# Attention stacks: both batch parities in one tensor per layer on partition halves, score and shifted-score matmuls on row tiles at partitions 0 and 64 and interleaved, with the clearing code removed

A Trainium2 kernel in raw Bass, reviewed for correctness before it was run.

## The reference

~~~python
import numpy as np
import jax
import jax.numpy as jnp
def _softmax(x, axis=-1):
    return jax.nn.softmax(x, axis=axis)
def _gelu(x):
    return jax.nn.gelu(x, approximate=True)
def _silu(x):
    return jax.nn.silu(x)
def _sigmoid(x):
    return jax.nn.sigmoid(x)
def _layernorm(x, axis=-1, eps=1e-05):
    m = jnp.mean(x, axis=axis, keepdims=True)
    v = jnp.var(x, axis=axis, keepdims=True)
    return (x - m) / jnp.sqrt(v + eps)
def _scatter_add(tgt, idx, src, axis=0):
    return tgt.at[idx].add(src)
def _segment_sum(src, seg, n):
    return jax.ops.segment_sum(src, seg, n)
kernel_name = 'mk_seq_preln_d2_jaxref_r8_5a2305'
def setup_inputs(seed: int=0):
    np.random.seed(seed)
    _w = jnp.asarray
    def _L0_attn_setup():
        import jax, jax.numpy as jnp
        import numpy as np
        NUM_HEADS = 16
        LAMBDA = 0.1
        HADAMARD_SCALE = 0.05
        ROPE_BASE = 10000.0
        def _rope(t):
            hd = t.shape[-1]
            S = t.shape[2]
            half = hd // 2
            inv_freq = 1.0 / ROPE_BASE ** (jnp.arange(half, dtype=jnp.float32) / half)
            ang = jnp.arange(S, dtype=jnp.float32)[:, None] * inv_freq[None, :]
            cos = jnp.cos(ang).astype(t.dtype)
            sin = jnp.sin(ang).astype(t.dtype)
            t1, t2 = (t[..., :half], t[..., half:])
            return jnp.concatenate([t1 * cos - t2 * sin, t2 * cos + t1 * sin], axis=-1)
        def _rotate_half(t):
            half = t.shape[-1] // 2
            return jnp.concatenate([-t[..., half:], t[..., :half]], axis=-1)
        key = jax.random.key(seed)
        ks = jax.random.split(key, 6)
        B, S, D = (2, 256, 128)
        scale = 1.0 / np.sqrt(D).astype(np.float32)
        x = jax.random.normal(ks[0], (B, S, D), jnp.float32)
        Wq = jax.random.normal(ks[1], (D, D), jnp.float32) * scale
        Wk = jax.random.normal(ks[2], (D, D), jnp.float32) * scale
        Wv = jax.random.normal(ks[3], (D, D), jnp.float32) * scale
        Wo = jax.random.normal(ks[4], (D, D), jnp.float32) * scale
        gate_w = jax.random.normal(ks[5], (D // NUM_HEADS,), jnp.float32) * 0.01
        return {'x': x, 'Wq': Wq, 'Wk': Wk, 'Wv': Wv, 'Wo': Wo, 'gate_w': gate_w}
    _L0_attn_in = _L0_attn_setup()
    def _L0_ffn_setup():
        import jax, jax.numpy as jnp
        import numpy as np
        HIDDEN = 128
        INTER = 512
        key = jax.random.key(seed)
        k1, k2, k3, k4, k5 = jax.random.split(key, 5)
        hidden_states = jax.random.normal(k1, (4, 256, HIDDEN), dtype=jnp.float32)
        W1 = jax.random.normal(k2, (HIDDEN, INTER), dtype=jnp.float32) * (1.0 / np.sqrt(HIDDEN))
        b1 = jax.random.normal(k3, (INTER,), dtype=jnp.float32) * 0.02
        W2 = jax.random.normal(k4, (INTER, HIDDEN), dtype=jnp.float32) * (1.0 / np.sqrt(INTER))
        b2 = jax.random.normal(k5, (HIDDEN,), dtype=jnp.float32) * 0.02
        return {'hidden_states': hidden_states, 'W1': W1, 'b1': b1, 'W2': W2, 'b2': b2}
    _L0_ffn_in = _L0_ffn_setup()
    def _L1_attn_setup():
        import jax, jax.numpy as jnp
        import numpy as np
        import math
        H = 16
        EPS = 1e-05
        key = jax.random.key(seed)
        ks = jax.random.split(key, 4)
        B, T, D = (2, 256, 128)
        s = 1.0 / math.sqrt(D)
        return {'x': jax.random.normal(ks[0], (B, T, D), dtype=jnp.float32), 'ln_g': jnp.ones((D,), jnp.float32), 'ln_b': jnp.zeros((D,), jnp.float32), 'Wq': jax.random.normal(ks[1], (D, D), jnp.float32) * s, 'bq': jnp.zeros((D,), jnp.float32), 'Wk': jax.random.normal(ks[2], (D, D), jnp.float32) * s, 'bk': jnp.zeros((D,), jnp.float32), 'Wv': jax.random.normal(ks[3], (D, D), jnp.float32) * s, 'bv': jnp.zeros((D,), jnp.float32)}
    _L1_attn_in = _L1_attn_setup()
    def _L1_ffn_setup():
        import jax, jax.numpy as jnp
        import numpy as np
        DIM = 128
        HIDDEN = 384
        SCALE = 1.0 / 127.0
        def _dequant(w_int, dtype):
            return w_int.astype(dtype) * jnp.asarray(SCALE, dtype)
        key = jax.random.key(seed)
        k_x, k_g, k_u, k_d = jax.random.split(key, 4)
        x = jax.random.normal(k_x, (4, 256, DIM), dtype=jnp.float32)
        w_gate = jax.random.randint(k_g, (HIDDEN, DIM), -127, 128, dtype=jnp.int32)
        w_up = jax.random.randint(k_u, (HIDDEN, DIM), -127, 128, dtype=jnp.int32)
        w_down = jax.random.randint(k_d, (DIM, HIDDEN), -127, 128, dtype=jnp.int32)
        return {'x': x, 'w_gate': w_gate, 'w_up': w_up, 'w_down': w_down}
    _L1_ffn_in = _L1_ffn_setup()
    _d = {'L0_attn_x': _L0_attn_in['x'], 'L0_attn_Wq': _L0_attn_in['Wq'], 'L0_attn_Wk': _L0_attn_in['Wk'], 'L0_attn_Wv': _L0_attn_in['Wv'], 'L0_attn_Wo': _L0_attn_in['Wo'], 'L0_attn_gate_w': _L0_attn_in['gate_w'], 'L0_ffn_W1': _L0_ffn_in['W1'], 'L0_ffn_b1': _L0_ffn_in['b1'], 'L0_ffn_W2': _L0_ffn_in['W2'], 'L0_ffn_b2': _L0_ffn_in['b2'], 'L1_attn_ln_g': _L1_attn_in['ln_g'], 'L1_attn_ln_b': _L1_attn_in['ln_b'], 'L1_attn_Wq': _L1_attn_in['Wq'], 'L1_attn_bq': _L1_attn_in['bq'], 'L1_attn_Wk': _L1_attn_in['Wk'], 'L1_attn_bk': _L1_attn_in['bk'], 'L1_attn_Wv': _L1_attn_in['Wv'], 'L1_attn_bv': _L1_attn_in['bv'], 'L1_ffn_w_gate': _L1_ffn_in['w_gate'], 'L1_ffn_w_up': _L1_ffn_in['w_up'], 'L1_ffn_w_down': _L1_ffn_in['w_down']}
    _x0 = _d['L0_attn_x']
    _d['L0_attn_x'] = jax.random.normal(jax.random.fold_in(jax.random.key(seed), 1), (8, 256, 128), dtype=_x0.dtype)
    del _x0
    return _d
def reference(L0_attn_x, L0_attn_Wq, L0_attn_Wk, L0_attn_Wv, L0_attn_Wo, L0_attn_gate_w, L0_ffn_W1, L0_ffn_b1, L0_ffn_W2, L0_ffn_b2, L1_attn_ln_g, L1_attn_ln_b, L1_attn_Wq, L1_attn_bq, L1_attn_Wk, L1_attn_bk, L1_attn_Wv, L1_attn_bv, L1_ffn_w_gate, L1_ffn_w_up, L1_ffn_w_down):
    def _L0_attn_ref(x, Wq, Wk, Wv, Wo, gate_w):
        import jax, jax.numpy as jnp
        import numpy as np
        NUM_HEADS = 16
        LAMBDA = 0.1
        HADAMARD_SCALE = 0.05
        ROPE_BASE = 10000.0
        def _rope(t):
            hd = t.shape[-1]
            S = t.shape[2]
            half = hd // 2
            inv_freq = 1.0 / ROPE_BASE ** (jnp.arange(half, dtype=jnp.float32) / half)
            ang = jnp.arange(S, dtype=jnp.float32)[:, None] * inv_freq[None, :]
            cos = jnp.cos(ang).astype(t.dtype)
            sin = jnp.sin(ang).astype(t.dtype)
            t1, t2 = (t[..., :half], t[..., half:])
            return jnp.concatenate([t1 * cos - t2 * sin, t2 * cos + t1 * sin], axis=-1)
        def _rotate_half(t):
            half = t.shape[-1] // 2
            return jnp.concatenate([-t[..., half:], t[..., :half]], axis=-1)
        B, S, D = x.shape
        H = NUM_HEADS
        hd = D // H
        def heads(W):
            return (x @ W.T).reshape(B, S, H, hd).transpose(0, 2, 1, 3)
        Q = _rope(heads(Wq))
        K = _rope(heads(Wk))
        V = heads(Wv)
        causal = jnp.tril(jnp.ones((S, S), dtype=bool))
        inv_sqrt_d = 1.0 / jnp.sqrt(jnp.asarray(hd, x.dtype))
        def attend(q, k):
            s = (jnp.einsum('bhsd,bhtd->bhst', q, k) + LAMBDA * jnp.einsum('bhsd,bhtd->bhst', q * q, k * k)) * inv_sqrt_d
            s = jnp.where(causal, s, jnp.asarray(-1000000000.0, s.dtype))
            a = jax.nn.softmax(s, axis=-1)
            return jnp.einsum('bhst,bhtd->bhsd', a, V)
        out1 = attend(Q, K)
        out2 = attend(_rotate_half(Q), _rotate_half(K))
        out = 0.5 * (out1 + out2) + HADAMARD_SCALE * (out1 * out2) * gate_w
        out = out.transpose(0, 2, 1, 3).reshape(B, S, D)
        return out @ Wo.T
    def _L0_ffn_ref(hidden_states, W1, b1, W2, b2):
        import jax, jax.numpy as jnp
        import numpy as np
        HIDDEN = 128
        INTER = 512
        h = jax.nn.relu(jnp.einsum('bsh,hi->bsi', hidden_states, W1) + b1)
        return jnp.einsum('bsi,ih->bsh', h, W2) + b2
    def _L1_attn_ref(x, ln_g, ln_b, Wq, bq, Wk, bk, Wv, bv):
        import jax, jax.numpy as jnp
        import numpy as np
        import math
        H = 16
        EPS = 1e-05
        B, T, D = x.shape
        mu = jnp.mean(x, axis=-1, keepdims=True)
        var = jnp.mean(jnp.square(x - mu), axis=-1, keepdims=True)
        xn = (x - mu) * jax.lax.rsqrt(var + EPS) * ln_g + ln_b
        q = (xn @ Wq + bq).reshape(B, T, H, D // H)
        k = (xn @ Wk + bk).reshape(B, T, H, D // H)
        v = (xn @ Wv + bv).reshape(B, T, H, D // H)
        scale = 1.0 / math.sqrt(D // H)
        attn = jnp.einsum('bnhd,bmhd->bnmh', q, k) * scale
        w = jax.nn.softmax(attn, axis=2)
        y = jnp.einsum('bnmh,bmhd->bnhd', w, v).reshape(B, T, D)
        return y
    def _L1_ffn_ref(x, w_gate, w_up, w_down):
        import jax, jax.numpy as jnp
        import numpy as np
        DIM = 128
        HIDDEN = 384
        SCALE = 1.0 / 127.0
        def _dequant(w_int, dtype):
            return w_int.astype(dtype) * jnp.asarray(SCALE, dtype)
        wg = _dequant(w_gate, x.dtype)
        wu = _dequant(w_up, x.dtype)
        wd = _dequant(w_down, x.dtype)
        gate = jnp.einsum('bsd,hd->bsh', x, wg)
        up = jnp.einsum('bsd,hd->bsh', x, wu)
        h = jax.nn.silu(gate) * up
        return jnp.einsum('bsh,dh->bsd', h, wd)
    x = L0_attn_x
    x = x + _L0_attn_ref(_layernorm(x, axis=-1), L0_attn_Wq, L0_attn_Wk, L0_attn_Wv, L0_attn_Wo, L0_attn_gate_w)
    x = x + _L0_ffn_ref(_layernorm(x, axis=-1), L0_ffn_W1, L0_ffn_b1, L0_ffn_W2, L0_ffn_b2)
    x = x + _L1_attn_ref(_layernorm(x, axis=-1), L1_attn_ln_g, L1_attn_ln_b, L1_attn_Wq, L1_attn_bq, L1_attn_Wk, L1_attn_bk, L1_attn_Wv, L1_attn_bv)
    x = x + _L1_ffn_ref(_layernorm(x, axis=-1), L1_ffn_w_gate, L1_ffn_w_up, L1_ffn_w_down)
    return x
_drawn_inputs = setup_inputs
def setup_inputs(seed=0):
    import zlib
    import numpy as np
    out = dict(_drawn_inputs(seed))
    spreads = {'L1_attn_ln_g': (1.0, 0.2),
     'L1_attn_ln_b': (0.0, 0.1),
     'L1_attn_bq': (0.0, 0.56),
     'L1_attn_bk': (0.0, 2.0),
     'L1_attn_bv': (0.0, 0.1)}
    factors = {'L0_attn_gate_w': 200.0, 'L0_ffn_b1': 3.307}
    for name, (base, spread) in spreads.items():
        noise = np.random.default_rng([zlib.crc32(name.encode()), seed]).standard_normal(out[name].shape)
        drawn = base * np.exp(spread * noise) if base else spread * noise
        out[name] = jnp.asarray(drawn.astype(out[name].dtype))
    for name, factor in factors.items():
        out[name] = (out[name] * factor).astype(out[name].dtype)
    return out
~~~

## The kernel before

This version passed the check below.

Parts that the change does not touch are left out, as marked.

~~~python
from contextlib import ExitStack
import numpy as np
import concourse.bass as bass
from concourse import mybir
ALU = mybir.AluOpType
ACT = mybir.ActivationFunctionType
AX = mybir.AxisListType
F32 = mybir.dt.float32
F16 = mybir.dt.float16
BF16 = mybir.dt.bfloat16
I32 = mybir.dt.int32
U32 = mybir.dt.uint32
P = 128
B, S, D = 8, 256, 128
H, HD = 16, 8
TPB = S // P
INTER = 512
NI = INTER // P
HIDDEN = 384
NG = HIDDEN // P
HC = H // 2
LAM = 0.1
HADAMARD = 0.05
EPS = 1e-5
TWO_ONES = 0x3C003C00
SCALE = 1.0 / 127.0
QSCALE = 1.0 / float(np.sqrt(HD))
MROW = 96
RING = 8
ORDER = tuple((n // B, n % B) for n in range(2 * B))
NPH = len(ORDER)
PV = (6, 10, 14)
EARLY = 4
STEP = ({"oT0": (1, 4), "norm_o": (1, 5), "zg": (1, 6), "z": (1, 7), "zT": (1, 9), "wo": (1, 10), "add_wo": (1, 11),
         "norm1": (1, 12), "xT1": (1, 15), "h0": (2, 1), "relu0": (2, 2), "relu1": (2, 4), "xb": (2, 4), "h1": (2, 5),
         "relu2": (2, 6), "relu3": (2, 7), "fa": (2, 7), "f": (2, 8), "add_f": (2, 9), "bn2": (2, 13), "norm2": (3, 2),
         "xT2": (3, 10), "copy_xT2": (3, 11), "q1": (3, 13), "qk1": (3, 13), "copy_q1": (3, 14), "copy_k1": (3, 14),
# ... lines 38 to 42 left out
BANK = {"oT0": 6, "wo": 7, "xT1": 7, "h0": 7, "h1": 7, "f": 6, "xT2": 6, "qk1": 6,
        "oT1": 6, "xT3": 7, "gu0": 7, "gu1": 7, "gu2": 7, "dn": 6}
STAGE_A = {4: dict(bn=-16, norm=-16, xT=-15, q=-13, k=-13, v=-10, rot_q=-12, rot_k=-11, sq_q=-11, sq_k=-10, hi=-9, lo=-7),
# ... lines 46 to 48 left out
A_BANK = {4: (6, 6, 7, 6), 5: (6, 6, 7, 6), 6: (6, 6, 7, 6), 7: (7, 7, 7, 6)}
LOADS = {(L, b): (L * B + b - 2, "mid") for L in range(2) for b in range(2, B)}
LOADS.update({(1, 0): (4, "late"), (1, 1): (5, "late")})
def phase(i):
    return ORDER[i] if 0 <= i < NPH else (None, None)
def when(L, b):
    return ORDER.index((L, b))
def slot_of(L, name, b):
    off, s = STEP_LAST0[name] if (L, b) == (0, B - 1) and name in STEP_LAST0 else STEP[L][name]
    return H * (when(L, b) + off) + s
def due(L, name, i, s):
    return [b for b in range(B) if slot_of(L, name, b) == H * i + s]
def m1_slot(i):
    return 1 if phase(i - 4)[0] == 1 else 0
def m0_slot(i):
    return 10 if phase(i - 1)[0] == 1 else 9
def last_pv_slot(i):
    return 1 if phase(i - 1)[0] == 1 else 2
def bank_uses():
    uses = []
# ... lines 69 to 72 left out
    for b, a in STAGE_A.items():
        uses += [(a[step], k, (name, b)) for name, step, k in zip(("xT0", "q", "k", "v0"), ("xT", "q", "k", "v"), A_BANK[b])]
    for i in range(NPH):
        uses += [(H * (i - 1) + m0_slot(i - 1), 6 if phase(i - 3)[0] == 1 else 7, ("mr0", i)), (H * i + m1_slot(i), 6, ("mr1", i))]
        L, b = ORDER[i]
        uses += [(slot_of(L, name, b), BANK[name], (name, b)) for name in BANK if name in STEP[L]]
    place, count = {}, [0] * 8
    for _, k, name in sorted(uses):
        count[k] += 1
        place[name] = (k, count[k])
    return place, count
def head_of_slot(s):
    return 2 * (4 * (s // 8) + s % 4) + (s % 8) // 4
def program(nc, x, w0, tab, small, w1, wint, ident, masks, out):
    with ExitStack() as ctx:
        def sb(name, shape, dt=F32):
            return ctx.enter_context(nc.sbuf_tensor(name, shape, dt))
        def sem(name):
            return ctx.enter_context(nc.semaphore(name))
        scr = [nc.dram_tensor("scr0", [B, 2, 4, P, S], F16, kind="Internal").ap(),
               nc.dram_tensor("scr1", [B, 2, 2, P, S], F16, kind="Internal").ap()]
        NS = [4, 2]
        xs = sb("xs", [P, B * TPB, D])
        W0 = sb("W0", [P, 6 * D + INTER + NI * D])
        TAB = sb("TAB", [P, 2, 2 * S])
        SM = sb("SM", [P, 4 * D + NI + 5])
        W1 = sb("W1", [P, 3 * D])
        WI = sb("WI", [P, 3 * HIDDEN], I32)
        IDF = sb("IDF", [P, P])
        MSF = sb("MSF", [P, 2, P])
        JUNK = sb("JUNK", [P, 3, 3, P], BF16)
        WGU = sb("WGU", [P, 2 * HIDDEN], F16)
        WD = sb("WD", [P, NG, D])
# ... lines 106 to 111 left out
        EPSC = sb("EPSC", [P, 3, TPB])
        NMN = sb("NMN", [P, 4, 2, TPB])
        ZO = sb("ZO", [P, 2])
        STAT = sb("STAT", [P, 4, 2, TPB, 6])
        MV = sb("MV", [P, 4, 2, TPB, 2])
        VE = sb("VE", [P, 4, 2, TPB])
        RS = sb("RS", [P, 4, 2, TPB])
        HOLD = sb("HOLD", [P, 8])
        HELD = sb("HELD", [P, H])
        HELN = sb("HELN", [P, 4, 2])
        XN = [[sb(f"XN{n}{p}", [P, TPB, D]) for p in range(2)] for n in range(4)]
        XT = [[sb(f"XT{n}{p}", [P, S]) for p in range(2)] for n in range(3)]
        XHL = [sb(f"XHL{p}", [P, 2, S], F16) for p in range(2)]
        TQ = [sb(f"TQ{p}", [P, 2, 2 * S]) for p in range(2)]
        QR = [sb(f"QR{p}", [P, 2, 2, S]) for p in range(2)]
        PR = [sb(f"PR{p}", [P, 2, 4, S], F16) for p in range(2)]
        QR1 = [sb(f"QR1{p}", [P, 2, S]) for p in range(2)]
        PR1 = [sb(f"PR1{p}", [P, 2, 2, S], F16) for p in range(2)]
        VA = sb("VA", [P, B * TPB, D])
        VP = [sb(f"VP{p}", [P, TPB, H * 32]) for p in range(2)]
        QS = [[sb(f"QS{L}{p}", [P, H, S], F16) for p in range(2)] for L in range(2)]
        KS = [[sb(f"KS{L}{p}", [P, H, S], F16) for p in range(2)] for L in range(2)]
        PB = sb("PB", [P, RING, 2 * S])
        NM = [sb(f"NM{p}", [P, H, 2]) for p in range(2)]
        MT = [[sb(f"MT{p}{c}", [HC, S], F16) for c in range(2)] for p in range(2)]
        OT = [[sb(f"OT{p}{c}", [P, S]) for c in range(2)] for p in range(2)]
        REC = sb("REC", [P, 16, 2])
        Y = sb("Y", [P, TPB * D])
        ZG = sb("ZG", [P, TPB * D])
        Z = sb("Z", [P, TPB * D])
        ZT = sb("ZT", [P, S])
        HR = sb("HR", [P, NI, S])
        TH = [sb(f"TH{j}", [P, S]) for j in range(NG)]
        GA = [sb(f"GA{j}", [P, S]) for j in range(2)]
        HG = sb("HG", [P, NG, S])
        bank = [ctx.enter_context(nc.psum_tensor(f"bank{n}", [P, 512], F32)) for n in range(8)]
        SB_, TB_, VB_ = bank[0:3], bank[3:5], bank[5]
        place, used = bank_uses()
        s_x = [sem(f"x_loaded_{n}") for n in range(4)]
        s_id, s_wqk, s_wv, s_tab = sem("identity_loaded"), sem("w0_qk_loaded"), sem("w0_v_loaded"), sem("rope_tables_loaded")
        s_msf, s_sm, s_w0 = sem("masks_loaded"), sem("small_loaded"), sem("rest_of_w0_loaded")
        s_w1, s_wi = sem("w1_loaded"), sem("wint_loaded")
        s_out = sem("out_stored")
        s_fill = [sem(f"bank{k}_filled") for k in range(8)]
        s_free = [sem(f"bank{k}_emptied") for k in range(8)]
        s_init = [[sem(f"stacks_cleared_{L}{p}") for p in range(2)] for L in range(2)]
        s_ones = [sem("stack_ones_0"), sem("stack_ones_1")]
        s_vz = sem("v_spread_cleared")
        s_v1 = sem("v_spread_ones")
        s_prep = sem("small_prepared")
        s_wprep = sem("weights_prepared")
        s_eps = sem("constants_set")
        s_zo = sem("zero_and_one")
        s_var = [sem(f"variance_{n}") for n in range(4)]
        s_stat = [sem(f"half_stats_{n}") for n in range(4)]
        s_rstd = [sem(f"rstd_{n}") for n in range(4)]
        s_xd = sem("normed_0_first")
        s_xn = [sem(f"normed_{n}") for n in range(4)]
        s_rot = sem("rope_sums")
        s_sq = sem("rope_squares")
        s_hi, s_lo = sem("hi_0"), sem("lo_0")
        s_scr = [[sem(f"scratch_{L}{p}") for p in range(2)] for L in range(2)]
        s_hi1, s_lo1 = sem("hi_1"), sem("lo_1")
        s_st = [[[sem(f"stack_{L}{p}{c}") for c in range(2)] for p in range(2)] for L in range(2)]
        s_s, s_mx = sem("scores"), sem("maxima")
        s_mi = [sem(f"maxima_in_{c}") for c in range(2)]
        s_t, s_e, s_cut = sem("shifted_scores"), sem("probs"), sem("probs_masked")
        s_vp, s_pv, s_o = sem("v_spread"), sem("pv_groups"), sem("o_evacuated")
        s_rec = [sem(f"o_reciprocals_{L}") for L in range(2)]
        s_zg, s_z, s_zt = sem("gate_part"), sem("gated"), sem("gatedT")
# ... lines 182 to 187 left out
        def filled(name, b):
            k, n = place[name, b]
            return s_fill[k], n
        def emptied(name, b):
            k, n = place[name, b]
            return s_free[k], n
        def empties(name, b):
            return s_free[place[name, b][0]], 1
        def psum(name, b):
            return bank[place[name, b][0]]
        def xt_(b):
            return xs[:, b * TPB:(b + 1) * TPB, :]
        def va_(b):
            return VA[:, b * TPB:(b + 1) * TPB, :]
        def halves(t):
            return t[:, 0:S].rearrange("q (t d) -> q t d", t=TPB)
        def upper(t):
            return t[:, S:2 * S].rearrange("q (t d) -> q t d", t=TPB)
        def row(r):
            return r.rearrange("q (o d) -> q o d", o=1).to_broadcast([P, TPB, D])
        @block.sync
        def _(sp):
            x_tiles = x.rearrange("b (t p) d -> p (b t) d", p=P)
            def load_x(n, lo, hi):
                sp.dma_start(xs[:, lo * TPB:hi * TPB], x_tiles[:, lo * TPB:hi * TPB]).then_inc(s_x[n], 16)
            load_x(0, 0, 1)
            sp.dma_start(IDF[:, :], ident).then_inc(s_id, 16)
            sp.dma_start(W0[:, 0:4 * D], w0[:, 0:4 * D]).then_inc(s_wqk, 16)
            load_x(1, 1, 2)
            sp.dma_start(TAB[:, :, :], tab).then_inc(s_tab, 16)
            sp.dma_start(W0[:, 4 * D:5 * D], w0[:, 4 * D:5 * D]).then_inc(s_wv, 16)
            load_x(2, 2, 4)
            sp.dma_start(MSF[:, :, :], masks).then_inc(s_msf, 16)
            load_x(3, 4, 8)
            sp.dma_start(SM[:, :], small).then_inc(s_sm, 16)
            sp.dma_start(W0[:, 5 * D:], w0[:, 5 * D:]).then_inc(s_w0, 16)
            sp.dma_start(W1[:, :], w1).then_inc(s_w1, 16)
            sp.dma_start(WI[:, :], wint).then_inc(s_wi, 16)
            def load_stack(L, b, c):
                p, R = b % 2, NS[L] * HD
                h = R // 2
                cs = slice(HC * c, HC * (c + 1))
                if b < 2:
                    sp.wait_ge(s_init[L][p], 4 if L else 2)
                    sp.wait_ge(s_ones[L], p + 1)
                else:
                    sp.wait_ge(s_t, H * when(L, b - 2) + HC * (c + 1))
                sp.wait_ge(s_scr[L][p], 32 * (b // 2 + 1))
                sq, sk = [scr[L][b:b + 1, n].rearrange("o s (d h) t -> (o s d) h t", h=H) for n in range(2)]
                for dst, src in ((QS[L][p][0:R, cs], sq[:, cs]), (QS[L][p][R:R + h, cs], sq[0:h, cs]),
                                 (KS[L][p][0:h, cs], sk[0:h, cs]), (KS[L][p][h:h + R, cs], sk[:, cs])):
                    sp.dma_start(dst, src).then_inc(s_st[L][p][c], 16)
            def store0(b):
                for n in range(2):
                    sp.wait_ge(s_lo, 2 * b + n + 1)
                    sp.dma_start(scr[0][b:b + 1, n].rearrange("o s f t -> f (o s) t"),
                                 PR[b % 2][:, n]).then_inc(s_scr[0][b % 2], 16)
            def store1(b):
                sp.wait_ge(s_lo1, b + 1)
                for n in range(2):
                    sp.dma_start(scr[1][b:b + 1, n].rearrange("o s f t -> f (o s) t"),
                                 PR1[b % 2][:, n]).then_inc(s_scr[1][b % 2], 16)
            def load_max(i, c):
                L, b = ORDER[i]
                sp.wait_ge(*emptied(f"mr{c}", i))
                sp.dma_start(QS[L][b % 2][MROW:MROW + 1, HC * c:HC * (c + 1), :], MT[i % 2][c][:, :]).then_inc(s_mi[c], 16)
            def store_out(b):
                sp.wait_ge(*emptied("dn", b))
                sp.dma_start(out[b:b + 1].rearrange("o (t p) d -> p (o t) d", p=P), xt_(b)).then_inc(s_out, 16)
            store0(0)
            for c in range(2):
                load_stack(0, 0, c)
            store0(1)
            for c in range(2):
                load_stack(0, 1, c)
            for b in range(2, EARLY):
                store0(b)
            for i in range(-1, NPH + 3):
                for (L, b), (j, _) in LOADS.items():
                    if j + 1 == i:
                        load_stack(L, b, 1)
                if 0 <= i < NPH:
                    load_max(i, 1)
                for b, a in STAGE_A.items():
                    if a["lo"] // H == i and a["lo"] % H < 4:
                        store0(b)
                for (L, b), (j, place_) in LOADS.items():
                    if j == i and place_ == "mid":
                        load_stack(L, b, 0)
                if i + 1 < NPH:
                    load_max(i + 1, 0)
                L, b = phase(i - 4)
# ... lines 280 to 284 left out
                for b, a in STAGE_A.items():
                    if a["lo"] // H == i and a["lo"] % H >= 4:
                        store0(b)
                for (L, b), (j, place_) in LOADS.items():
                    if j == i and place_ == "late":
                        load_stack(L, b, 0)
            sp.wait_ge(s_out, 16 * B)
        @block.gpsimd
        def _(pool):
            for n, v in enumerate((EPS, -0.5, -1.0)):
                pool.memset(EPSC[:, n], v).then_inc(s_eps, 1)
            pool.wait_ge(s_eps, 3)
            for p in range(2):
                pool.memset(KS[0][p][MROW:P].bitcast(U32), TWO_ONES).then_inc(s_ones[0], 1)
                pool.wait_ge(s_ones[0], p + 1)
            def rstd(n, b):
                p, chain = b % 2, s_rstd[n]
                pool.wait_ge(s_var[n], b + 1)
                pool.tensor_tensor(VE[:, n, p], MV[:, n, p, :, 1], EPSC[:, 0], ALU.add).then_inc(chain, 1)
                pool.tensor_tensor(NMN[:, n, p], MV[:, n, p, :, 0], EPSC[:, 2], ALU.mult).then_inc(chain, 1)
                pool.wait_ge(chain, 3 * b + 2)
                pool.tensor_tensor(RS[:, n, p], VE[:, n, p], EPSC[:, 1], ALU.pow).then_inc(chain, 1)
            def norm(n, b):
                p = b % 2
                rstd(n, b)
                pool.wait_ge(s_rstd[n], 3 * b + 3)
                for t in range(TPB):
                    ins = pool.tensor_scalar(XN[n][p][:, t], xs[:, b * TPB + t], NMN[:, n, p, t:t + 1],
                                             RS[:, n, p, t:t + 1], ALU.add, ALU.mult)
                ins.then_inc(s_xn[n], 1)
            def rotate(b, n):
                pool.wait_ge(*emptied("qk"[n], b))
# ... lines 317 to 320 left out
            def spread_v(i):
                L, b = ORDER[i]
                if L == 0:
                    pool.wait_ge(*emptied("v0", b))
                else:
                    pool.wait_ge(*emptied("mr1", when(0, b) + 4))
                if i >= 2:
                    pool.wait_ge(s_pv, 4 * (i - 1))
                dst = VP[i % 2][:, :, :].rearrange("q t (c r) -> q t c r", r=64)
                for e in range(2):
                    ins = pool.tensor_copy(dst[:, :, :, 40 * e:40 * e + 8],
                                           va_(b).rearrange("q t (c f d) -> q t c f d", f=2, d=HD)[:, :, :, e])
                ins.then_inc(s_vp, 1)
            def cut(i, s):
                pool.wait_ge(s_e, H * i + s + 1)
                pool.tensor_tensor(HELD[:, s:s + 1], EPSC[:, 0, 0:1], EPSC[:, 0, 0:1], ALU.add)
                r = s % RING
# ... lines 338 to 354 left out
            for i in range(-1, NPH + 2):
                for s in range(H):
                    if phase(i)[0] == 0 and s % 2 == 1:
                        cut(i, s)
                    for b in due(0, "zg", i, s):
# ... lines 360 to 369 left out
                    for b in due(0, "xb", i, s):
                        pool.wait_ge(s_xn[1], b + 1)
                        pool.tensor_tensor(xt_(b), xt_(b), row(b2_row), ALU.add).then_inc(s_xb, 1)
                    for b in due(0, "norm2", i, s):
                        norm(2, b)
                    for b in due(1, "bv", i, s):
                        pool.wait_ge(s_xn[2], b + 1)
                        pool.tensor_tensor(xt_(b), xt_(b), row(bv_row), ALU.add).then_inc(s_bv, 1)
                    for b in due(0, "lo1", i, s):
                        pool.wait_ge(s_hi1, b + 1)
                        pool.tensor_tensor(PR1[b % 2][:, :, 1], QR1[b % 2][:, :, :], PR1[b % 2][:, :, 0],
                                           ALU.subtract).then_inc(s_lo1, 1)
                    if s == 8 and i + 1 < NPH:
                        spread_v(i + 1)
                    for b, a in STAGE_A.items():
                        if a["norm"] == H * i + s:
                            norm(0, b)
                        for n, step in enumerate(("rot_q", "rot_k")):
                            if a[step] == H * i + s:
                                rotate(b, n)
                    if i == -1 and s in (8, 13):
                        pool.wait_ge(*((s_vp, 1) if s == 8 else (s_xn[0], 3)))
                        pool.memset(KS[1][s // 13][MROW:P].bitcast(U32), TWO_ONES).then_inc(s_ones[1], 1)
                        pool.wait_ge(s_ones[1], s // 13 + 1)
        @block.scalar
        def _(act):
            act.wait_ge(s_zo, 2)
            def fill(dst, k):
                shape = list(dst.shape)
                src = ZO[0:shape[0], k:k + 1]
                return act.copy(dst, src.to_broadcast(shape))
            def clear(t, done):
                fill(t.rearrange("q h t -> q (h t)").bitcast(F32), 0).then_inc(done, 1)
            def copy_xt(b):
                act.wait_ge(*filled("xT0", b))
                act.copy(XT[0][b % 2][:, :], psum("xT0", b)[:, 0:S]).then_inc(*empties("xT0", b))
            def square(b, n):
                p = b % 2
                act.wait_ge(s_rot, 2 * b + n + 1)
                act.activation(QR[p][:, n, 1], QR[p][:, n, 0], ACT.Square,
                               scale=float(np.sqrt(LAM / QSCALE)) if n == 0 else 1.0).then_inc(s_sq, 1)
            def copy_v(b):
                act.wait_ge(*filled("v0", b))
                act.copy(va_(b), halves(psum("v0", b))).then_inc(*empties("v0", b))
            def high(b):
                p = b % 2
                if b >= 2:
                    act.wait_ge(s_scr[0][p], 32 * (b // 2))
                for n in range(2):
                    act.wait_ge(s_sq, 2 * b + n + 1)
                    act.copy(PR[p][:, n, 0:2], QR[p][:, n]).then_inc(s_hi, 1)
            clear(QS[0][0][:, :, :], s_init[0][0])
            clear(KS[0][0][0:MROW], s_init[0][0])
            copy_xt(0)
            copy_xt(1)
            for b in range(EARLY):
                square(b, 0)
                square(b, 1)
                copy_v(b)
                high(b)
                if b + 2 < EARLY:
                    copy_xt(b + 2)
            for q in range(2):
                fill(VP[q][:, :, :].rearrange("q t c -> q (t c)"), 0).then_inc(s_vz, 1)
            def exp(i, s):
                act.wait_ge(s_t, H * i + s + 1)
                if 4 * i + s // 4 >= 2:
                    act.wait_ge(s_pv, 4 * i + s // 4 - 1)
                n = 384 if ORDER[i][0] == 0 else 512
                act.activation(PB[:, s % RING, 0:n], TB_[s % 2][:, 0:n], ACT.Exp).then_inc(s_e, 1)
            def row_max(i, c):
                act.wait_ge(*filled(f"mr{c}", i))
                act.copy(MT[i % 2][c][:, :], psum(f"mr{c}", i)[0:HC, 0:S]).then_inc(*empties(f"mr{c}", i))
            def evac_o(i, c):
                act.wait_ge(s_pv, 4 * i + 2 * c + 2)
# ... lines 445 to 452 left out
            for i in range(-1, NPH + 2):
                for s in range(H):
                    if s == last_pv_slot(i) + 1 and 0 <= i - 1 < NPH:
                        evac_o(i - 1, 1)
                    for b in due(0, "copy_xT2", i, s):
# ... lines 458 to 501 left out
                        if a["xT"] == H * i + s:
                            copy_xt(b)
                        for n, step in enumerate(("sq_q", "sq_k")):
                            if a[step] == H * i + s:
                                square(b, n)
                        if a["v"] == H * i + s:
                            copy_v(b)
                        if a["hi"] == H * i + s:
                            high(b)
                    if i == -1 and s in (2, 6, 9, 12):
                        n = (2, 6, 9, 12).index(s)
                        cs = slice(HC * (n % 2), HC * (n % 2 + 1))
                        clear(QS[1][n // 2][:, cs], s_init[1][n // 2])
                    if i in (0, 1) and s in (6, 12):
                        cs = slice(HC * (s // 12), HC * (s // 12 + 1))
                        clear(KS[1][i][0:MROW, cs], s_init[1][i])
        @block.vector
        def _(dve):
            for k in range(2):
                dve.memset(ZO[:, k:k + 1], float(k)).then_inc(s_zo, 1)
            dve.memset(QS[0][1][:, :].bitcast(U32), 0).then_inc(s_init[0][1], 1)
            def held(k):
                dve.memset(HOLD[:, k:k + 1], 0.0)
            def variance(n, b):
                p, chain = b % 2, s_stat[n]
                for t in range(TPB):
                    dve.bn_stats(STAT[:, n, p, t], xs[:, b * TPB + t]).then_inc(chain, 1)
                dve.wait_ge(chain, TPB * (b + 1))
                held(n)
                for t in range(TPB):
# ... lines 532 to 542 left out
                dve.wait_ge(*filled(name, b))
                dve.tensor_tensor(TQ[p][:, n], psum(name, b)[:, :], TAB[:, n], ALU.mult).then_inc(*empties(name, b))
            def low(b):
                p = b % 2
                for n in range(2):
                    dve.wait_ge(s_hi, 2 * b + n + 1)
                    dve.tensor_tensor(PR[p][:, n, 2:4], QR[p][:, n], PR[p][:, n, 0:2], ALU.subtract).then_inc(s_lo, 1)
            dve.wait_ge(s_x[0], 16)
            variance(0, 0)
            dve.memset(KS[0][1][0:MROW, 0:HC].bitcast(U32), 0)
            normalise(0)
            dve.wait_ge(s_x[1], 16)
            variance(0, 1)
            normalise(1)
            dve.memset(KS[0][1][0:MROW, HC:H].bitcast(U32), 0).then_inc(s_init[0][1], 1)
            dve.wait_ge(s_tab, 16)
            for n in range(2):
                product(0, n)
            dve.wait_ge(s_x[2], 16)
            variance(0, 2)
            normalise(2)
            for n in range(2):
                product(1, n)
            low(0)
# ... lines 567 to 576 left out
            def maximum(i, s):
                g = H * i + s
                m, o = NM[i % 2], SB_[g % 3]
                dve.wait_ge(s_s, g + 1)
                if ORDER[i][0] == 0:
                    dve.tensor_tensor_reduce(JUNK[:, g % 3, 0], o[:, 0:P], MSF[:, 1], -1.0, 3e38, ALU.add, ALU.min,
                                             accum_out=m[:, s, 0:1])
                    dve.tensor_tensor_reduce(JUNK[:, g % 3, 1:3], o[:, P:3 * P].rearrange("q (n k) -> q n k", n=2), MSF[:, :], -1.0,
                                             3e38, ALU.add, ALU.min, accum_out=m[:, s, 1:2]).then_inc(s_mx, 1)
                else:
                    dve.tensor_reduce(m[:, s, 0:2], o[:, :].rearrange("q (n k) -> q n k", n=2), AX.X, ALU.max,
                                      negate=True).then_inc(s_mx, 1)
            def norm_o(L, c):
                o = psum(f"oT{L}", c)[:, :].rearrange("q (n r) -> q n r", r=32)
                dve.wait_ge(*filled(f"oT{L}", c))
                dve.reciprocal(REC[:, :, :], o[:, :, 16:18]).then_inc(s_rec[L], 1)
                dve.wait_ge(s_rec[L], c + 1)
                dve.tensor_tensor(Y[:, :].rearrange("q (n e d) -> q n e d", e=2, d=HD),
                                  o[:, :, 0:16].rearrange("q n (e d) -> q n e d", e=2),
                                  REC[:, :, :].rearrange("q n (e o) -> q n e o", o=1).to_broadcast([P, 16, 2, HD]),
# ... lines 597 to 664 left out
        def _(pe):
# ... lines 666 to 673 left out
            def fills(name, b):
                return s_fill[place[name, b][0]], 1
            def norm_t(name, n, b):
                m = into(name, b)
# ... lines 678 to 680 left out
            def norm_t0(b):
                if b < EARLY:
                    pe.wait_ge(s_xd, b + 1)
                else:
                    pe.wait_ge(s_xn[0], b + 1 - EARLY)
                norm_t("xT0", 0, b)
            def project(b, n):
                pe.wait_ge(*emptied("xT0", b))
                m = into("qk"[n], b)
                for half, w in enumerate(((wq, wrq), (wk, wrk))[n]):
                    ins = pe.matmul(m[:, half * S:(half + 1) * S], w, XT[0][b % 2][:, :], start=True, stop=True)
                ins.then_inc(*fills("qk"[n], b))
            def project_v(b):
                m = into("v0", b)
                for t in range(TPB):
                    ins = pe.matmul(m[:, t * D:(t + 1) * D], XT[0][b % 2][:, t * P:(t + 1) * P], wv, start=True, stop=True)
                ins.then_inc(*fills("v0", b))
            pe.wait_ge(s_id, 16)
# ... lines 699 to 701 left out
                for n in range(2):
                    project(b, n)
                if b + 1 < EARLY:
                    norm_t0(b + 1)
                if b == 0:
                    pe.wait_ge(s_wv, 16)
                project_v(b)
            for k in range(3):
                pe.wait_ge(s_free[k], used[k])
            def scores(i, s):
                (L, b), g = ORDER[i], H * i + s
                p = b % 2
                if s % HC == 0:
                    pe.wait_ge(s_st[L][p][s // HC], 64 * (b // 2 + 1))
                if g >= 3:
                    pe.wait_ge(s_mx, g - 2)
                q, k, o = QS[L][p][0:MROW, s], KS[L][p][0:MROW, s], SB_[g % 3]
                if L == 0:
                    pe.matmul(o[:, 0:P], q[:, 0:P], k[:, 0:P], start=True, stop=True)
                    ins = pe.matmul(o[:, P:3 * P], q[:, P:2 * P], k[:, :], start=True, stop=True)
                else:
                    pe.matmul(o[:, 0:S], q[:, 0:P], k[:, :], start=True, stop=True)
                    ins = pe.matmul(o[:, S:2 * S], q[:, P:2 * P], k[:, :], start=True, stop=True)
                ins.then_inc(s_s, 1)
            def max_rows(i, c, m):
                pe.wait_ge(s_mx, H * i + HC * (c + 1))
                cs = slice(HC * c, HC * (c + 1))
                pe.transpose(m[0:HC, 0:P], NM[i % 2][:, cs, 0], IDF[:, :])
                pe.transpose(m[0:HC, P:2 * P], NM[i % 2][:, cs, 1], IDF[:, :]).then_inc(*fills(f"mr{c}", i))
            def shifted(i, s):
                (L, b), g = ORDER[i], H * i + s
                if s % HC == 0:
                    pe.wait_ge(s_mi[s // HC], 16 * (i + 1))
                if g >= 2:
                    pe.wait_ge(s_e, g - 1)
                q, k, o = QS[L][b % 2][:, s], KS[L][b % 2][:, s], TB_[s % 2]
                pe.matmul(o[:, 0:S], k[:, 0:P], q[:, :], start=True, stop=True)
                if L == 0:
                    ins = pe.matmul(o[:, S:S + P], k[:, P:2 * P], q[:, P:2 * P], start=True, stop=True)
                else:
                    ins = pe.matmul(o[:, S:2 * S], k[:, P:2 * P], q[:, :], start=True, stop=True)
                ins.then_inc(s_t, 1)
            def pv(i, g):
                L, b = ORDER[i]
                if L == 0:
                    pe.wait_ge(s_cut, HC * b + 2 * g + 2)
                else:
                    pe.wait_ge(s_e, H * i + 4 * g + 4)
                if g == 0:
                    pe.wait_ge(s_vp, i + 1)
                if g % 2 == 0 and 2 * i + g // 2 > 0:
                    pe.wait_ge(s_o, 2 * i + g // 2)
                for kt in range(TPB):
                    for j in range(4):
                        s = 4 * g + j
                        v = VP[i % 2][:, kt, 32 * (8 * (g // 2) + 2 * j + g % 2):][:, 0:32]
                        pr = PB[:, s % RING]
                        if L == 0 and kt == 1:
                            o, pr = VB_[32 * j:32 * j + 32, P:S], pr[:, S:S + P]
                        else:
                            o, pr = VB_[32 * j:32 * j + 32, 0:S], pr[:, kt * S:(kt + 1) * S]
                        ins = pe.matmul(o, v, pr, start=(g % 2 == 0 and kt == 0), stop=True, skip_group_check=True)
                ins.then_inc(s_pv, 1)
            def turn_o(L, c):
# ... lines 766 to 803 left out
            def project1(c, n):
# ... lines 805 to 807 left out
                else:
                    m = psum("qk1", c)
                ins = pe.matmul(m[:, n * S:(n + 1) * S], W1[:, n * D:(n + 1) * D], XT[2][c % 2][:, :], start=True, stop=True)
                if n == 1:
                    ins.then_inc(*fills("qk1", c))
            def project1_v(c, m):
                pe.wait_ge(*emptied("xT2", c))
                for t in range(TPB):
                    pe.matmul(m[:, S + t * D:S + (t + 1) * D], XT[2][c % 2][:, t * P:(t + 1) * P], W1[:, 2 * D:3 * D],
                              start=True, stop=True)
            def ffn1_in(c, j):
                if j == 0:
# ... lines 820 to 834 left out
            for i in range(-1, NPH + 2):
                if i == 0:
                    for k in range(3, 6):
                        pe.wait_ge(s_free[k], used[k])
                    pe.wait_ge(s_sm, 16)
                    pe.wait_ge(s_w0, 16)
                    pe.wait_ge(s_w1, 16)
                    pe.wait_ge(s_x[3], 16)
                if i == 3:
                    pe.wait_ge(s_wprep, 2)
                for s in range(H):
                    if i + 1 < NPH:
                        scores(i + 1, s)
                    if 0 <= i < NPH:
                        shifted(i, s)
                    if s == last_pv_slot(i) and 0 <= i - 1 < NPH:
                        pv(i - 1, 3)
                    if s == m1_slot(i) and 0 <= i < NPH:
                        m = into("mr1", i)
                        for b in due(0, "v1", i, s):
                            project1_v(b, m)
                        max_rows(i, 1, m)
                    if s in PV and 0 <= i < NPH:
                        pv(i, PV.index(s))
                    if s == m0_slot(i) and i + 1 < NPH:
                        m = into("mr0", i + 1)
                        for b in due(0, "zT", i, s):
# ... lines 862 to 868 left out
                    for b in due(0, "xT1", i, s):
                        pe.wait_ge(s_xn[1], b + 1)
                        norm_t("xT1", 1, b)
                    for h in range(2):
# ... lines 873 to 877 left out
                    for b in due(0, "xT2", i, s):
                        pe.wait_ge(s_xn[2], b + 1)
                        norm_t("xT2", 2, b)
                    for n, name in enumerate(("q1", "qk1")):
# ... lines 882 to 888 left out
                    for b in due(1, "xT3", i, s):
                        pe.wait_ge(s_xn[3], b + 1)
                        norm_t("xT3", 3, b)
                    for b, a in STAGE_A.items():
# ... lines 893 to 899 left out
def _program_inputs(inputs):
# ... lines 901 to 913 left out
    w0 = np.concatenate([a["L0_attn_Wq"][feat].T, a["L0_attn_Wq"][rot].T, a["L0_attn_Wk"][feat].T,
                         a["L0_attn_Wk"][rot].T, a["L0_attn_Wv"].T, a["L0_attn_Wo"].T, a["L0_ffn_W1"],
                         a["L0_ffn_W2"].reshape(NI, P, D).transpose(1, 0, 2).reshape(P, NI * D)], 1)
    def rows(v):
        return np.broadcast_to(v[None, :], (P, D))
    def col(v):
        return v.reshape(-1, P).T
    small = np.concatenate([rows(np.tile(a["L0_attn_gate_w"], H)), rows(a["L0_ffn_b2"]), rows(a["L1_attn_bv"]),
# ... lines 922 to 930 left out
def kernel(**inputs):
# ... lines 932 to 935 left out
    args = {n: nc.dram_tensor(f"in_{n}", v.shape, mybir.dt.from_np(v.dtype), kind="ExternalInput").ap()
            for n, v in arrays.items()}
    out = nc.dram_tensor("out_x", (B, S, D), F32, kind="ExternalOutput").ap()
# ... lines 939 to 942 left out
~~~

## The change

The stacked Q and K operands of even and odd batches now share one tensor per layer, even batches on partitions 0-63 and odd batches on 64-127, with the row of negated maxima placed directly after the data rows. Each matmul contracts only the rows it needs (48 or 24, plus one for the shift), so the zero padding and all its clearing work disappear. Score matmuls of the next phase and shifted matmuls of the current phase use opposite halves of the array, and they are issued alternately so that they can overlap. One GpSimd memset per layer fills K with ones, which supplies the row that multiplies the maxima.

~~~diff
--- before.py
+++ after.py
@@ -24,9 +24,8 @@
 EPS = 1e-5
 TWO_ONES = 0x3C003C00
 SCALE = 1.0 / 127.0
 QSCALE = 1.0 / float(np.sqrt(HD))
-MROW = 96
 RING = 8
 ORDER = tuple((n // B, n % B) for n in range(2 * B))
 NPH = len(ORDER)
 PV = (6, 10, 14)
@@ -91,8 +90,9 @@
             return ctx.enter_context(nc.semaphore(name))
         scr = [nc.dram_tensor("scr0", [B, 2, 4, P, S], F16, kind="Internal").ap(),
                nc.dram_tensor("scr1", [B, 2, 2, P, S], F16, kind="Internal").ap()]
         NS = [4, 2]
+        ROWS = [6 * HD, 3 * HD]
         xs = sb("xs", [P, B * TPB, D])
         W0 = sb("W0", [P, 6 * D + INTER + NI * D])
         TAB = sb("TAB", [P, 2, 2 * S])
         SM = sb("SM", [P, 4 * D + NI + 5])
@@ -128,10 +128,10 @@
         QR1 = [sb(f"QR1{p}", [P, 2, S]) for p in range(2)]
         PR1 = [sb(f"PR1{p}", [P, 2, 2, S], F16) for p in range(2)]
         VA = sb("VA", [P, B * TPB, D])
         VP = [sb(f"VP{p}", [P, TPB, H * 32]) for p in range(2)]
-        QS = [[sb(f"QS{L}{p}", [P, H, S], F16) for p in range(2)] for L in range(2)]
-        KS = [[sb(f"KS{L}{p}", [P, H, S], F16) for p in range(2)] for L in range(2)]
+        QS = [sb(f"QS{L}", [P, H, S], F16) for L in range(2)]
+        KS = [sb(f"KS{L}", [P, H, S], F16) for L in range(2)]
         PB = sb("PB", [P, RING, 2 * S])
         NM = [sb(f"NM{p}", [P, H, 2]) for p in range(2)]
         MT = [[sb(f"MT{p}{c}", [HC, S], F16) for c in range(2)] for p in range(2)]
         OT = [[sb(f"OT{p}{c}", [P, S]) for c in range(2)] for p in range(2)]
@@ -153,9 +153,8 @@
         s_w1, s_wi = sem("w1_loaded"), sem("wint_loaded")
         s_out = sem("out_stored")
         s_fill = [sem(f"bank{k}_filled") for k in range(8)]
         s_free = [sem(f"bank{k}_emptied") for k in range(8)]
-        s_init = [[sem(f"stacks_cleared_{L}{p}") for p in range(2)] for L in range(2)]
         s_ones = [sem("stack_ones_0"), sem("stack_ones_1")]
         s_vz = sem("v_spread_cleared")
         s_v1 = sem("v_spread_ones")
         s_prep = sem("small_prepared")
@@ -224,19 +223,18 @@
             sp.dma_start(W1[:, :], w1).then_inc(s_w1, 16)
             sp.dma_start(WI[:, :], wint).then_inc(s_wi, 16)
             def load_stack(L, b, c):
                 p, R = b % 2, NS[L] * HD
-                h = R // 2
+                h, r0 = R // 2, P // 2 * (b % 2)
                 cs = slice(HC * c, HC * (c + 1))
                 if b < 2:
-                    sp.wait_ge(s_init[L][p], 4 if L else 2)
-                    sp.wait_ge(s_ones[L], p + 1)
+                    sp.wait_ge(s_ones[L], 1)
                 else:
                     sp.wait_ge(s_t, H * when(L, b - 2) + HC * (c + 1))
                 sp.wait_ge(s_scr[L][p], 32 * (b // 2 + 1))
                 sq, sk = [scr[L][b:b + 1, n].rearrange("o s (d h) t -> (o s d) h t", h=H) for n in range(2)]
-                for dst, src in ((QS[L][p][0:R, cs], sq[:, cs]), (QS[L][p][R:R + h, cs], sq[0:h, cs]),
-                                 (KS[L][p][0:h, cs], sk[0:h, cs]), (KS[L][p][h:h + R, cs], sk[:, cs])):
+                for dst, src in ((QS[L][r0:r0 + R, cs], sq[:, cs]), (QS[L][r0 + R:r0 + R + h, cs], sq[0:h, cs]),
+                                 (KS[L][r0:r0 + h, cs], sk[0:h, cs]), (KS[L][r0 + h:r0 + h + R, cs], sk[:, cs])):
                     sp.dma_start(dst, src).then_inc(s_st[L][p][c], 16)
             def store0(b):
                 for n in range(2):
                     sp.wait_ge(s_lo, 2 * b + n + 1)
@@ -249,9 +247,10 @@
                                  PR1[b % 2][:, n]).then_inc(s_scr[1][b % 2], 16)
             def load_max(i, c):
                 L, b = ORDER[i]
                 sp.wait_ge(*emptied(f"mr{c}", i))
-                sp.dma_start(QS[L][b % 2][MROW:MROW + 1, HC * c:HC * (c + 1), :], MT[i % 2][c][:, :]).then_inc(s_mi[c], 16)
+                r = P // 2 * (b % 2) + ROWS[L]
+                sp.dma_start(QS[L][r:r + 1, HC * c:HC * (c + 1), :], MT[i % 2][c][:, :]).then_inc(s_mi[c], 16)
             def store_out(b):
                 sp.wait_ge(*emptied("dn", b))
                 sp.dma_start(out[b:b + 1].rearrange("o (t p) d -> p (o t) d", p=P), xt_(b)).then_inc(s_out, 16)
             store0(0)
@@ -293,11 +292,10 @@
         def _(pool):
             for n, v in enumerate((EPS, -0.5, -1.0)):
                 pool.memset(EPSC[:, n], v).then_inc(s_eps, 1)
             pool.wait_ge(s_eps, 3)
-            for p in range(2):
-                pool.memset(KS[0][p][MROW:P].bitcast(U32), TWO_ONES).then_inc(s_ones[0], 1)
-                pool.wait_ge(s_ones[0], p + 1)
+            for L in range(2):
+                pool.memset(KS[L][:, :, :].bitcast(U32), TWO_ONES).then_inc(s_ones[L], 1)
             def rstd(n, b):
                 p, chain = b % 2, s_rstd[n]
                 pool.wait_ge(s_var[n], b + 1)
                 pool.tensor_tensor(VE[:, n, p], MV[:, n, p, :, 1], EPSC[:, 0], ALU.add).then_inc(chain, 1)
@@ -386,21 +384,15 @@
                             norm(0, b)
                         for n, step in enumerate(("rot_q", "rot_k")):
                             if a[step] == H * i + s:
                                 rotate(b, n)
-                    if i == -1 and s in (8, 13):
-                        pool.wait_ge(*((s_vp, 1) if s == 8 else (s_xn[0], 3)))
-                        pool.memset(KS[1][s // 13][MROW:P].bitcast(U32), TWO_ONES).then_inc(s_ones[1], 1)
-                        pool.wait_ge(s_ones[1], s // 13 + 1)
         @block.scalar
         def _(act):
             act.wait_ge(s_zo, 2)
             def fill(dst, k):
                 shape = list(dst.shape)
                 src = ZO[0:shape[0], k:k + 1]
                 return act.copy(dst, src.to_broadcast(shape))
-            def clear(t, done):
-                fill(t.rearrange("q h t -> q (h t)").bitcast(F32), 0).then_inc(done, 1)
             def copy_xt(b):
                 act.wait_ge(*filled("xT0", b))
                 act.copy(XT[0][b % 2][:, :], psum("xT0", b)[:, 0:S]).then_inc(*empties("xT0", b))
             def square(b, n):
@@ -417,10 +409,8 @@
                     act.wait_ge(s_scr[0][p], 32 * (b // 2))
                 for n in range(2):
                     act.wait_ge(s_sq, 2 * b + n + 1)
                     act.copy(PR[p][:, n, 0:2], QR[p][:, n]).then_inc(s_hi, 1)
-            clear(QS[0][0][:, :, :], s_init[0][0])
-            clear(KS[0][0][0:MROW], s_init[0][0])
             copy_xt(0)
             copy_xt(1)
             for b in range(EARLY):
                 square(b, 0)
@@ -507,20 +497,12 @@
                         if a["v"] == H * i + s:
                             copy_v(b)
                         if a["hi"] == H * i + s:
                             high(b)
-                    if i == -1 and s in (2, 6, 9, 12):
-                        n = (2, 6, 9, 12).index(s)
-                        cs = slice(HC * (n % 2), HC * (n % 2 + 1))
-                        clear(QS[1][n // 2][:, cs], s_init[1][n // 2])
-                    if i in (0, 1) and s in (6, 12):
-                        cs = slice(HC * (s // 12), HC * (s // 12 + 1))
-                        clear(KS[1][i][0:MROW, cs], s_init[1][i])
         @block.vector
         def _(dve):
             for k in range(2):
                 dve.memset(ZO[:, k:k + 1], float(k)).then_inc(s_zo, 1)
-            dve.memset(QS[0][1][:, :].bitcast(U32), 0).then_inc(s_init[0][1], 1)
             def held(k):
                 dve.memset(HOLD[:, k:k + 1], 0.0)
             def variance(n, b):
                 p, chain = b % 2, s_stat[n]
@@ -548,14 +530,12 @@
                     dve.wait_ge(s_hi, 2 * b + n + 1)
                     dve.tensor_tensor(PR[p][:, n, 2:4], QR[p][:, n], PR[p][:, n, 0:2], ALU.subtract).then_inc(s_lo, 1)
             dve.wait_ge(s_x[0], 16)
             variance(0, 0)
-            dve.memset(KS[0][1][0:MROW, 0:HC].bitcast(U32), 0)
             normalise(0)
             dve.wait_ge(s_x[1], 16)
             variance(0, 1)
             normalise(1)
-            dve.memset(KS[0][1][0:MROW, HC:H].bitcast(U32), 0).then_inc(s_init[0][1], 1)
             dve.wait_ge(s_tab, 16)
             for n in range(2):
                 product(0, n)
             dve.wait_ge(s_x[2], 16)
@@ -707,41 +687,49 @@
                     pe.wait_ge(s_wv, 16)
                 project_v(b)
             for k in range(3):
                 pe.wait_ge(s_free[k], used[k])
-            def scores(i, s):
+            def operands(i, s, rows):
+                L, b = ORDER[i]
+                half = slice(P // 2 * (b % 2), P // 2 * (b % 2) + ROWS[L] + rows)
+                return QS[L][half, s], KS[L][half, s]
+            def scores(i, s, qt):
                 (L, b), g = ORDER[i], H * i + s
-                p = b % 2
-                if s % HC == 0:
-                    pe.wait_ge(s_st[L][p][s // HC], 64 * (b // 2 + 1))
-                if g >= 3:
-                    pe.wait_ge(s_mx, g - 2)
-                q, k, o = QS[L][p][0:MROW, s], KS[L][p][0:MROW, s], SB_[g % 3]
+                if qt == 0:
+                    if s % HC == 0:
+                        pe.wait_ge(s_st[L][b % 2][s // HC], 64 * (b // 2 + 1))
+                    if g >= 3:
+                        pe.wait_ge(s_mx, g - 2)
+                (q, k), o = operands(i, s, 0), SB_[g % 3]
                 if L == 0:
-                    pe.matmul(o[:, 0:P], q[:, 0:P], k[:, 0:P], start=True, stop=True)
-                    ins = pe.matmul(o[:, P:3 * P], q[:, P:2 * P], k[:, :], start=True, stop=True)
+                    if qt == 0:
+                        pe.matmul(o[:, 0:P], q[:, 0:P], k[:, 0:P], start=True, stop=True)
+                    else:
+                        pe.matmul(o[:, P:3 * P], q[:, P:2 * P], k[:, :], start=True, stop=True).then_inc(s_s, 1)
                 else:
-                    pe.matmul(o[:, 0:S], q[:, 0:P], k[:, :], start=True, stop=True)
-                    ins = pe.matmul(o[:, S:2 * S], q[:, P:2 * P], k[:, :], start=True, stop=True)
-                ins.then_inc(s_s, 1)
+                    if qt == 0:
+                        pe.matmul(o[:, 0:S], q[:, 0:P], k[:, :], start=True, stop=True)
+                    else:
+                        pe.matmul(o[:, S:2 * S], q[:, P:2 * P], k[:, :], start=True, stop=True).then_inc(s_s, 1)
             def max_rows(i, c, m):
                 pe.wait_ge(s_mx, H * i + HC * (c + 1))
                 cs = slice(HC * c, HC * (c + 1))
                 pe.transpose(m[0:HC, 0:P], NM[i % 2][:, cs, 0], IDF[:, :])
                 pe.transpose(m[0:HC, P:2 * P], NM[i % 2][:, cs, 1], IDF[:, :]).then_inc(*fills(f"mr{c}", i))
-            def shifted(i, s):
+            def shifted(i, s, kt):
                 (L, b), g = ORDER[i], H * i + s
-                if s % HC == 0:
-                    pe.wait_ge(s_mi[s // HC], 16 * (i + 1))
-                if g >= 2:
-                    pe.wait_ge(s_e, g - 1)
-                q, k, o = QS[L][b % 2][:, s], KS[L][b % 2][:, s], TB_[s % 2]
-                pe.matmul(o[:, 0:S], k[:, 0:P], q[:, :], start=True, stop=True)
-                if L == 0:
-                    ins = pe.matmul(o[:, S:S + P], k[:, P:2 * P], q[:, P:2 * P], start=True, stop=True)
+                if kt == 0:
+                    if s % HC == 0:
+                        pe.wait_ge(s_mi[s // HC], 16 * (i + 1))
+                    if g >= 2:
+                        pe.wait_ge(s_e, g - 1)
+                (q, k), o = operands(i, s, 1), TB_[s % 2]
+                if kt == 0:
+                    pe.matmul(o[:, 0:S], k[:, 0:P], q[:, :], start=True, stop=True)
+                elif L == 0:
+                    pe.matmul(o[:, S:S + P], k[:, P:2 * P], q[:, P:2 * P], start=True, stop=True).then_inc(s_t, 1)
                 else:
-                    ins = pe.matmul(o[:, S:2 * S], k[:, P:2 * P], q[:, :], start=True, stop=True)
-                ins.then_inc(s_t, 1)
+                    pe.matmul(o[:, S:2 * S], k[:, P:2 * P], q[:, :], start=True, stop=True).then_inc(s_t, 1)
             def pv(i, g):
                 L, b = ORDER[i]
                 if L == 0:
                     pe.wait_ge(s_cut, HC * b + 2 * g + 2)
@@ -842,12 +830,13 @@
                     pe.wait_ge(s_x[3], 16)
                 if i == 3:
                     pe.wait_ge(s_wprep, 2)
                 for s in range(H):
-                    if i + 1 < NPH:
-                        scores(i + 1, s)
-                    if 0 <= i < NPH:
-                        shifted(i, s)
+                    for part in range(2):
+                        if i + 1 < NPH:
+                            scores(i + 1, s, part)
+                        if 0 <= i < NPH:
+                            shifted(i, s, part)
                     if s == last_pv_slot(i) and 0 <= i - 1 < NPH:
                         pv(i - 1, 3)
                     if s == m1_slot(i) and 0 <= i < NPH:
                         m = into("mr1", i)
~~~

## The check

The check is the build for the chip, then a run in the instruction-level simulator with its race detector on. The run must end, and the outputs must be finite and agree with the reference within bounds. The ways it can end:

A. it passes
B. a data race: two accesses to the same memory (SBUF, PSUM or DRAM) that nothing orders, a PSUM bank conflict among them
C. a semaphore race: a wait that different increments can meet, or an increment or clear that is not ordered with a wait and can change what the wait sees
D. deadlock or hang: instructions wait on each other for ever, whether the build finds the cycle, the simulator stops, or the run times out
E. NaN or inf turns up in an output or on the way
F. wrong values: finite, but they differ from the reference by more than the check allows
G. a read of memory that was never written or still holds another tile's data, or an access out of bounds
H. the build refuses the kernel: no space, an operand or instruction that the hardware rules do not allow, or a check of the builder such as low-precision accumulation
I. the chip stops the program with an error

## The review, before the run

**Row coverage.** The riskiest step is dropping every clear of `QS` and `KS`.
- Layer 0 has `R=32, h=16`. The loads write Q rows `r0..r0+32` and `r0+32..r0+48`, and K rows `r0..r0+16` and `r0+16..r0+48`. `ROWS[0]=48` matches.
- Layer 1 has `R=16, h=8`, so 24 rows are written and `ROWS[1]=24`.
- `scores` reads exactly these rows.
- `shifted` reads one more. On the Q side that is `r = P // 2 * (b % 2) + ROWS[L]`, written by `load_max` and awaited through `s_mi`. On the K side it is a row of ones from the memset that no load overwrites.
- No unwritten byte is read. The largest half ends at 64+49=113.

**Ones before loads.** `s_ones[L]` now gets one increment, and `load_stack` waits for 1 when `b < 2`. Later loads follow on the same queue. PE sees the ones through memset, `s_ones`, sync engine, DMA, `s_st`. The removed Pool waits on `s_ones` counted two increments of one semaphore, and there is now only one per semaphore. All visible uses of `s_init`, `MROW` and `clear` are gone.

**Reuse of stacks.** Loading batch b waits for `s_t >= H*when(L,b-2)+HC*(c+1)`. `s_t` is raised only by the second shifted matmul of a head, and that batch's scores are earlier in PE order. The other parity lies on other partitions. The old kernel already had unordered writers on disjoint partitions of one tensor (`KS[0][0][0:MROW]` and `[MROW:P]`), and it passed.

**Maxima row.** `load_max(i)` follows `max_rows(i)` through `emptied`. PE reaches that after all of `shifted(i-2)`, the last reader of the row. Scores still running do not read it.

**Lost transitive order.** The sync engine no longer learns ACT and DVE progress from `s_init`. Its DMAs have their own waits (`s_lo`, `s_lo1`, `s_scr`, `emptied`). PE has `s_xd`, `s_free`, `s_e` and `s_mx`. Nothing visible leaned on the lost edge. The DVE memset between `variance(0,0)` and `normalise(0)` was filler: batch 1 runs the same pair with nothing between.

**PSUM.** The PSUM page of the Trainium skill says that two row tiles writing one bank × quadrant collide.
- Here neighbouring scores and shifted matmuls use opposite halves but different banks: `SB_[g % 3]` is banks 0-2 and `TB_[s % 2]` is banks 3-4.
- At a phase boundary the half flips. `SB_` moves to the next bank (g to g+1), and `TB_` goes from `TB_[1]` to `TB_[0]`.
- Any reuse of a bank within the `SB_` or `TB_` ring waits on `s_mx` or `s_e`.
- Phase 7 to 8 mixes 49 rows at partition 64 with 24 rows at 0, which are disjoint.
- Each matmul is its own start/stop group, as before.

**Interleaving and deadlock.** This deserves the least trust. `s_s` for `scores(i+1,s)` now comes after the waits of `shifted(i,s,0)`.
- `s_e >= g-1` needs `exp(i,s-2)`, whose inputs belong to earlier slots. A cycle would need ACT work before that exp to depend on DVE work after `maximum(i+1,s)`.
- At s=8, `s_mi[1]` needs `max_rows(i,1)` from slot 0 or 1. That needs `maximum(i,15)`, whose scores were issued in the previous iteration.
- At s=0, `s_mi[0]` comes from slot 9 or 10 of the previous iteration.
- No cycle appears, though parts of the ACT and DVE schedules are not shown.

**Counts.** `s_s` and `s_t` still rise once per head. The waits sit only in part 0, before the first write.

**Build rules.** Both operands start at 0 or 64, and 24, 25, 48 and 49 rows fit tiles of 32 or 64. SBUF use falls.

**Numerics.** Only zero products were removed, and the fp16 maximum is unchanged.

Chances: A 86%, B 3%, C 1%, D 3%, E 1%, F 2%, G 1%, H 3%, I 0%.

Forecast: A

## The result

The version passed the check. It also gave the right result on a Trainium2 chip.

## Why

The run ended with correct outputs and a clean race detector, and the chip agreed. The changed lines account for this as follows.

**No unwritten or stale byte enters a contraction.** `operands` cuts both stacks to `ROWS[L] + rows` partitions from 0 or 64.
- In layer 0, `load_stack` writes 32+16 Q rows and 16+32 K rows, and `ROWS[0]` is 48. In layer 1 it writes 16+8 and 8+16, and `ROWS[1]` is 24.
- `scores` passes `rows=0` and stops before the maxima row. `shifted` passes 1 and includes it.
- Had `scores` included the extra row too, its first use would read a Q row that `load_max` had not yet filled. The simulator fills such memory with NaN, and the clears that once hid it are gone. (not run)

**The ones survive.** `pool.memset(KS[L][:, :, :].bitcast(U32), TWO_ONES)` fills all of K, and the loads then overwrite only the data rows. The row at offset 48 or 24 in each half keeps its ones.
- `sp.wait_ge(s_ones[L], 1)` puts the memset before the first load of either half. PE is behind that load through `s_st`.
- Each `s_ones` now has a single increment. The old threshold `p + 1` would have left the odd batch waiting for 2 for ever. (not run)

**Two batches can share a tensor.** `ORDER` has eight batches per layer, so phase parity equals batch parity even across the layer change. The scores of phase i+1 and the shifted matmuls of phase i therefore always sit on opposite halves.
- A half is reloaded only after `sp.wait_ge(s_t, H * when(L, b - 2) + HC * (c + 1))`. `s_t` rises with the last shifted matmul of a head, and that batch's scores stand earlier in PE's order.
- The maxima row is rewritten only after `emptied(f"mr{c}", i)`. Its transposes come after every shifted matmul of phase i-2 in PE's order.

**Row tiles keep apart in PSUM.** The PSUM page of the Trainium skill states that two row tiles writing one bank and quadrant at once collide.
- Scores use banks 0-2 and shifted matmuls use banks 3-4. At a phase change both move to another bank, because `g` advances by one and `s` goes from 15 back to 0.
- Within these two rings, a bank returns to use only after `pe.wait_ge(s_mx, g - 2)` or `pe.wait_ge(s_e, g - 1)`. Both waits stand in part 0, before the first write to the bank.
- One bank shared by both streams would have put two row tiles into it. (not run)

**The interleaving closes no cycle.** In slot s of phase i, PE now meets the `s_e` wait of `shifted(i, s, 0)` before it issues `scores(i+1, s, 1)`, which raises `s_s`.
- That wait needs exp of head s-2, whose shifted matmuls stand in an earlier slot. The exp in turn waits on `s_pv` counts from pv groups also placed earlier, such as `pv(i, 0)` in slot 6 for heads 8 to 11.
- The `s_mi[1]` wait at head 8 needs the maxima of heads 8 to 15 of phase i, whose scores were issued in the previous trip of the i loop.

**Not settled.** Parts of the ACT, DVE and Pool schedules are left out, so the absence of a cycle there rests on the run. The same holds for any ordering that the old `s_init` waits gave in passing. No run shows which single wait is indispensable, and no timing is shown.

## On a chip

A simulator pass leaves open how far matmuls on different row halves really overlap; the TensorE page of the Trainium skill describes the overlap, and in this code the bank rings keep the two streams apart. The version also gave the right result on a Trainium2 chip, which settles this kernel's values there but neither how far the matmuls overlap nor its speed, since nothing shown measures those.

## The review in hindsight

The forecast was right. The deciding step was row coverage: the review matched the loads (32+16 and 16+32, 16+8 and 8+16) against `ROWS` and then concluded "No unwritten byte is read." With every clear removed, a Q slice longer than the rows written would read memory that the simulator fills with NaN.

It also checked the bank change at the phase boundary, where the row half flips, and the place of `s_mi` at heads 0 and 8.

One step was thinner than it looked. It said that opposite halves meet in neighbouring matmuls and worked out phase 7 to 8, but did not give the reason that this holds for every phase: B is even, so batch parity follows phase parity through the change of layer. The definition of `ORDER` shows it.

For the interleaving it followed `s_e` to "earlier slots" and did not walk exp's own `s_pv` waits, though `exp` and `PV` are printed. The walk comes out clean as far as the code is printed.

## What to carry to other kernels

When zero padding is cut from a contraction, add up the rows that each load writes and compare the sum with the slice that each matmul reads, the extra row of ones or maxima included, because clears may have hidden an unwritten row. When clearing code goes, recount every wait that counted its increments and look for other order that the wait gave in passing. When matmuls move to separate row tiles of one tiling mode, check that any two on different row tiles, neighbouring or not, write different PSUM banks or quadrants or have a wait that covers the earlier one or an explicit drain between them, also where the halves swap, since the hardware does not arbitrate such writes. When two streams are interleaved more finely, trace each wait that now stands before an increment it used to follow.
